# A change to a kernel

A Trainium2 kernel in raw Bass. Each change is traced through the code before it is run; then its result is given, and at the end why.

## The inputs

From the reference program:

~~~python
kernel_name = 'mk_recurrent_d2_jaxref_r4_2cc86b'
~~~

The reference program's inputs, by name, type and shape:

~~~text
L0_attn_hidden: float32 [8, 512, 256]
L0_attn_W_in: float32 [1024, 256]
L0_attn_conv_w: float32 [512, 1, 4]
L0_attn_conv_b: float32 [512]
L0_attn_Wx: float32 [96, 512]
L0_attn_Wdt: float32 [512, 64]
L0_attn_bdt: float32 [512]
L0_attn_A_log: float32 [512, 16]
L0_attn_D: float32 [512]
L0_attn_conv_w_b: float32 [512, 1, 4]
L0_attn_conv_b_b: float32 [512]
L0_attn_Wx_b: float32 [96, 512]
L0_attn_Wdt_b: float32 [512, 64]
L0_attn_bdt_b: float32 [512]
L0_attn_A_b_log: float32 [512, 16]
L0_attn_D_b: float32 [512]
L0_attn_W_out: float32 [256, 512]
L0_ffn_Wr: float32 [8, 256]
L0_ffn_br: float32 [8]
L0_ffn_Wl1: float32 [8, 256, 1024]
L0_ffn_bl1: float32 [8, 1024]
L0_ffn_Wl2: float32 [8, 512, 256]
L0_ffn_bl2: float32 [8, 256]
L0_ffn_biases_N: float32 [8]
L1_attn_ln1_g: float32 [256]
L1_attn_ln1_b: float32 [256]
L1_attn_wq: float32 [256, 256]
L1_attn_wk: float32 [256, 256]
L1_attn_wv: float32 [256, 256]
L1_attn_wo: float32 [256, 256]
L1_attn_ln2_g: float32 [256]
L1_attn_ln2_b: float32 [256]
L1_attn_cms_w1: float32 [3, 256, 1024]
L1_attn_cms_b1: float32 [3, 1024]
L1_attn_cms_w2: float32 [3, 1024, 256]
L1_attn_cms_b2: float32 [3, 256]
L1_ffn_W: float32 [256, 256]
L1_ffn_b: float32 [256]
L1_ffn_V_r: float32 [256, 32]
L1_ffn_C: float32 [256, 32]
~~~

## The kernel

This version passes the check below. Parts that the changes do not touch are left out, as marked.

~~~python
import concourse.bass as bass
from concourse import mybir
from contextlib import ExitStack
P = 128
NB, L, DM = 8, 512, 256
DI, NS, R, KC = 512, 16, 64, 4
NE, HE = 8, 512
NH, HD = 16, 16
LV, HID = 3, 1024
RX = R + 2 * NS
RC = 32
NC = L // P
TC = NB * NC
KD = DM // P
DB = DI // P
HB = HE // P
SEG = L + 1
EPS = 1e-5
RING = 2
HS = 4
TPB = -(-(2 * TC + NE - 1) // (NB * RING)) * RING
T0 = (TPB + 1) // 2
NT = TPB * (NB - 1) + T0
assert NT >= 2 * TC + NE - 1
CW = 0
CB = CW + 2 * DB * KC
BD = CB + 2 * DB
SD = BD + 2 * DB
AL = SD + 2 * DB
# ... lines 30 to 35 left out
class Chain:
    def __init__(self, eng, sem, base=0):
        self.eng, self.sem, self.base, self.n = eng, sem, base, 0
    def mark(self, ins):
        self.n += 1
        ins.then_inc(self.sem, 1)
    def link(self, ins):
        self.mark(ins)
        self.eng.wait_ge(self.sem, self.base + self.n)
def apart(eng, sem):
    eng.sem_inc(sem, 1)
def bass_mamba_moe_then_linear_attention_mlp(nc, x, w_inT, w_xT, w_dtT, w_outT, cols0, rows0, w_rT, wl1, bl1c, wl2, bl2,
# ... lines 48 to 51 left out
    ALU = mybir.AluOpType
    ACT = mybir.ActivationFunctionType
    AX = mybir.AxisListType.X
    def scratch(name, shape):
        return nc.dram_tensor(name, shape, f32, kind="Internal").ap()
# ... lines 57 to 64 left out
    with ctx:
        def sb(name, shape, dt=f32, where=ctx):
            return where.enter_context(nc.sbuf_tensor(name, shape, dt))
        def sem(name):
            return ctx.enter_context(nc.semaphore(name))
        bank = [ctx.enter_context(nc.psum_tensor(f"bank{i}", [P, 512], f32)) for i in range(8)]
# ... lines 71 to 76 left out
        def s0(name, shape, dt=f32):
            return sb(name, shape, dt, lay0)
# ... lines 79 to 82 left out
        cols = s0("cols", [P, NCOL0])
        held = s0("held", [P, TC * DM])
        xa = held[:, :].rearrange("p (c d) -> p c d", d=DM)
        def part(at, n, inner):
            return held[:, at:at + n].rearrange("p (k m) -> p k m", m=inner)
        N_W1, N_W2, N_YA = KD * 2 * HE, HB * DM, NC * DI
        assert RING * (N_W1 + N_W2) + N_YA <= TC * DM
        w_sem = sem("weights_in")
        N_W = 6
        placed, zeroed, grouped = sem("placed"), sem("zeroed"), sem("grouped")
        layR = ExitStack()
        with layR:
            def sr(name, shape, dt=f32):
                return sb(name, shape, dt, layR)
# ... lines 97 to 125 left out
            def _(sp):
# ... lines 127 to 139 left out
                sp.dma_start(w_in[:, :, :], w_inT.rearrange("(k p) m -> p k m", p=P)).then_inc(w_sem, 16)
                sp.dma_start(cols[:, :], cols0).then_inc(w_sem, 16)
                for d in range(2):
                    sp.dma_start(w_x[:, d, :, :], w_xT[d].rearrange("(k p) m -> p k m", p=P)).then_inc(w_sem, 16)
# ... lines 144 to 149 left out
            def _(pool):
                def step(ins):
                    count[0] += 1
                    ins.then_inc(g0, 1)
                    pool.wait_ge(g0, count[0])
                count = [0]
# ... lines 156 to 166 left out
            def _(act):
                for b in range(NB):
                    act.wait_ge(var0, b + 1)
                    nc.scalar.activation(sd[:, NC * b:NC * (b + 1)], rs[:, NC * b:NC * (b + 1)], ACT.Sqrt).then_inc(std0, 1)
                    for k in range(KD):
                        act.wait_ge(aT_ps, KD * b + k + 1)
                        if b >= 2 and k == 0:
                            act.wait_ge(aT_outs[b % 2], 16 * (b // 2))
                        nc.scalar.activation(xaT[b % 2][:, k, :], bank[2 * (b % 2) + k][:, :], ACT.Copy).then_inc(aT_ready, 1)
                act.wait_ge(shift, 1)
                nc.scalar.activation(ex[:, :, :], ex[:, :, :], ACT.Exp).then_inc(exped, 1)
            @blockR.vector
            def _(dve):
                ch = Chain(dve, v0)
                def tt(o, a, c, op):
                    ch.link(nc.vector.tensor_tensor(o, a, c, op))
                for b in range(NB):
# ... lines 184 to 190 left out
                    ch.link(last)
                    nc.vector.tensor_scalar(rs[:, cs[0]:cs[-1] + 1], mv[:, cs[0]:cs[-1] + 1, 1], EPS, None, ALU.add).then_inc(var0, 1)
                    dve.wait_ge(std0, b + 1)
                    ch.link(nc.vector.reciprocal(rs[:, cs[0]:cs[-1] + 1], sd[:, cs[0]:cs[-1] + 1]))
# ... lines 195 to 202 left out
                def over_chunks(row):
                    return row.rearrange("p (c e) -> p c e", c=1).broadcast_to(whole)
# ... lines 205 to 216 left out
                tt(m1[:, :, :], over_chunks(iota_e[:, :]), idxf[:, :, 1:2].broadcast_to(whole), ALU.is_equal)
                nc.vector.tensor_tensor(ms[:, :, :], m0[:, :, :], m1[:, :, :], ALU.add).then_inc(chosen, 1)
                dve.wait_ge(cnt_ps, 1)
                totals = bank[6][:, 0:TC * NE].rearrange("p (c e) -> p c e", e=NE)
# ... lines 221 to 243 left out
                ch.link(nc.vector.reduce_sum(ownf[:, :, :], own[:, :, :], axis=AX))
                ch.link(nc.vector.tensor_scalar(owner[:, :], ownf[:, :, 0], float(NE - 1), None, ALU.min))
                dve.wait_ge(exped, 1)
                ch.link(nc.vector.reduce_sum(red[:, :, :], ex[:, :, :], axis=AX))
                ch.link(nc.vector.reciprocal(red[:, :, :], red[:, :, :]))
                tt(ex[:, :, :], ex[:, :, :], red[:, :, :].broadcast_to(whole), ALU.mult)
                tt(tmp[:, :, :], ex[:, :, :], ms[:, :, :], ALU.mult)
                ch.link(nc.vector.reduce_sum(red[:, :, :], tmp[:, :, :], axis=AX))
                ch.link(nc.vector.reciprocal(red[:, :, :], red[:, :, :]))
                tt(ex[:, :, :], ex[:, :, :], red[:, :, :].broadcast_to(whole), ALU.mult)
                for k, m in enumerate((m0, m1)):
                    tt(tmp[:, :, :], m[:, :, :], ex[:, :, :], ALU.mult)
                    ch.link(nc.vector.reduce_sum(share[:, k, :].rearrange("p (c a) -> p c a", a=1), tmp[:, :, :], axis=AX))
            @blockR.tensor
            def _(pe):
                pe.wait_ge(g0, 7)
                pe.wait_ge(wr_in, 32)
                def scores(b):
                    for c in range(NC):
                        for k in range(KD):
                            last = nc.tensor.matmul(bank[7][:, (NC * b + c) * NE:(NC * b + c + 1) * NE],
                                                    xaT[b % 2][:, k, c * P:(c + 1) * P], w_r[:, k, :],
                                                    start=(k == 0), stop=(k == KD - 1))
                    return last
                for b in range(NB):
                    pe.wait_ge(xa_ready, b + 1)
                    for k in range(KD):
                        for c in range(NC):
                            last = nc.tensor.transpose(bank[2 * (b % 2) + k][:, c * P:(c + 1) * P],
                                                       xa[:, NC * b + c, k * P:(k + 1) * P], ident[:, :])
                        last.then_inc(aT_ps, 1)
                    pe.wait_ge(aT_ready, KD * (b + 1))
                    last = scores(b)
                last.then_inc(sc_ps, 1)
                pe.wait_ge(chosen, 1)
                flat = ms[:, :, :].rearrange("p c e -> p (c e)")
                nc.tensor.matmul(bank[5][:, 0:TC * NE], before[:, :], flat, start=True, stop=True)
                nc.tensor.matmul(bank[6][:, 0:TC * NE], ones[:, :], flat, start=True, stop=True).then_inc(cnt_ps, 1)
        with lay0:
            one_row = s0("one_row", [1, P])
            xnT = s0("xnT", [P, KD, L])
            xpad = s0("xpad", [P, DB, L + 2 * (KC - 1)])
            zs = s0("zs", [P, DB, L])
            xc = [s0(f"xc{i}", [P, DB, L]) for i in range(2)]
            dt = [s0(f"dt{i}", [P, DB, L]) for i in range(2)]
            u = [s0(f"u{i}", [P, DB, L]) for i in range(2)]
            xdT = s0("xdT", [R + 2 * NS, L])
            ct = [s0(f"ct{i}", [P, NC, NS]) for i in range(2)]
            bb = [s0(f"bb{i}", [P, 2, L]) for i in range(2)]
            dA = [s0(f"dA{i}", [P, DB, SEG]) for i in range(2)]
            hs = [s0(f"hs{i}", [P, DB, SEG]) for i in range(HS)]
            yacc = part(RING * (N_W1 + N_W2), N_YA, DI)
            ysum = s0("ysum", [P, DB, L])
            so = s0("so", [P, NC, DM])
            w1 = [part(i * N_W1, N_W1, 2 * HE) for i in range(RING)]
            w2 = [part(RING * N_W1 + i * N_W2, N_W2, DM) for i in range(RING)]
            b1 = [s0(f"b1_{i}", [P, 2 * HB]) for i in range(RING)]
            b2 = [s0(f"b2_{i}", [1, DM]) for i in range(RING)]
            xg = [s0(f"xg{i}", [P, DM]) for i in range(RING)]
            yg = [s0(f"yg{i}", [P, DM]) for i in range(RING)]
            xgT = s0("xgT", [P, KD, P])
            sa = s0("sa", [P, HB, P])
            hE = s0("hE", [P, HB, P])
            setup_v, setup_g, setup_a = sem("setup_v"), sem("setup_g"), sem("setup_a")
            xnT_in, p_ps, p_used = sem("xnT_in"), sem("prep_ps"), sem("prep_used")
            conv_chain, conv_done, xc_ready = sem("conv_chain"), sem("conv_done"), sem("xc_ready")
            b_stored, bb_in = sem("b_stored"), [sem("bb_in0"), sem("bb_in1")]
            a_chain, sp_done, dt_sum, u_ready = sem("a_chain"), sem("sp_done"), sem("dt_sum"), sem("u_ready")
            dA_ready, dBu_ready, scan_done = sem("dA_ready"), sem("dBu_ready"), sem("scan_done")
            hT_ready, hT_used, yb_ps = sem("hT_ready"), sem("hT_used"), sem("yb_ps")
            y_read, y_chain, y_ready, o_ps, so_ready, so_stored = (sem(n) for n in ("y_read", "y_chain", "y_ready", "o_ps", "so_ready", "so_stored"))
            e_in = [sem(f"expert_in{i}") for i in range(RING)]
            y_st = [sem(f"yg_stored{i}") for i in range(RING)]
            xgT_ps, xgT_ready, ab_ps, sa_ready, hE_ready, l2_ps, yg_ready = (
                sem(n) for n in ("xgT_ps", "xgT_ready", "ab_ps", "sa_ready", "hE_ready", "l2_ps", "yg_ready"))
            PREP = {n: [] for n in range(NS)}
            for k in range(DB):
                PREP[k].append(("proj", k))
                PREP[min(1 + k, 3)].append(("conv", k))
                PREP[6 + k].append(("dt", k))
            PREP[4] += [("gate z", 0)] + [("silu", k) for k in range(DB)]
            PREP[5].append(("xd", 0))
            PREP[9] += [("soft", 0), ("c", 0)]
            USE = {"proj": 0, "xd": 4, "dt": 5, "c": 9}
            def tile_pieces(d, none):
                out = {n: [] for n in range(NS)}
                for i in range(0 if none else T0 if d == 0 else TPB - T0):
                    for at, piece in enumerate(("x", "up", "gate", "down")):
                        out[3 * i + at].append((piece, i + d * T0))
                return out
            def units(b, last):
                for d in range(2):
                    yield d, 2 * b + d, tile_pieces(d, last and d == 1), not (last and d == 1)
            def batches(eng, body):
                body(0, False)
                with eng.Fori(0, NB - 2) as b:
                    body(b + 1, False)
                body(NB - 1, True)
            def later(number):
                return not (isinstance(number, int) and number == 0)
            block = lay0.enter_context(nc.Block())
            @block.sync
            def _(sp):
                def load_tile(t, i):
                    r = i % RING
                    e = sp.value_load(owner[0:1, bass.ds(t, 1)], min_val=0, max_val=NE - 1)
                    sp.dma_start(xg[r][:, :], xg_dram[bass.ds(t * P, P), :]).then_inc(e_in[r], 16)
                    sp.dma_start(w1[r][:, :, :], wl1[e].rearrange("(k p) h -> p k h", p=P)).then_inc(e_in[r], 16)
                    sp.dma_start(w2[r][:, :, :], wl2[e].rearrange("(k p) d -> p k d", p=P)).then_inc(e_in[r], 16)
                    sp.dma_start(b1[r][:, :], bl1c[e]).then_inc(e_in[r], 16)
                    sp.dma_start(b2[r][:, :], bl2[bass.ds(e, 1), :]).then_inc(e_in[r], 16)
                def load_pair(d, p):
                    sp.dma_start(bb[p % 2][:, :, :], b_dram[d, 2 * p:2 * p + 2, :].partition_broadcast(P)).then_inc(bb_in[p % 2], 16)
                def store_b(d, unit):
                    sp.wait_ge(p_used, 10 * unit + USE["xd"] + 1)
                    sp.dma_start(b_dram[d], xdT[R:R + NS, :]).then_inc(b_stored, 16)
                    sp.wait_ge(b_stored, 16 * (unit + 1))
                    apart(sp, idle)
                sp.dma_start(xnT[:, :, :], xnT_dram[0]).then_inc(xnT_in, 16)
                sp.sem_inc(so_stored, 16)
                for q in y_st:
                    sp.sem_inc(q, 16)
                store_b(0, 0)
                for p in range(2):
                    load_pair(0, p)
                sp.wait_ge(grouped, 16 * 2 * TC)
                for i in range(RING):
                    load_tile(i, i)
                sp.wait_ge(dBu_ready, 2)
                load_pair(0, 2)
                def body(b, last):
                    for d, unit, tiles, more in units(b, last):
                        for n in range(NS):
                            if n == 4 and d == 0 and later(b):
                                sp.wait_ge(so_ready, 2 * b)
                                sp.dma_start(s_dram[b - 1], so[:, :, :]).then_inc(so_stored, 16)
                            if n == 4 and d == 0 and not last:
                                sp.wait_ge(p_used, 10 * (unit + 1) + DB)
                                sp.dma_start(xnT[:, :, :], xnT_dram[b + 1]).then_inc(xnT_in, 16)
                            if n == 8 and more:
                                store_b(1 - d, unit + 1)
                            for piece, i in tiles[n]:
                                if piece == "down":
                                    t = TPB * b + i
                                    sp.wait_ge(yg_ready, t + 2)
                                    sp.dma_start(yg_dram[bass.ds(t * P, P), :], yg[i % RING][:, :]).then_inc(y_st[i % RING], 16)
                                    if not (last and i + RING >= T0):
                                        load_tile(t + RING, i)
                            if n % 2 == 0:
                                p = n // 2 + 3
                                if p < NS // 2 or more:
                                    sp.wait_ge(dBu_ready, NS * unit + n + 4)
                                    load_pair(d if p < NS // 2 else 1 - d, p % (NS // 2))
                batches(sp, body)
                sp.wait_ge(so_ready, 2 * NB)
# ... lines 399 to 403 left out
            def _(pool):
# ... lines 405 to 409 left out
                for c in range(TC):
                    for k in range(2):
                        nc.gpsimd.indirect_dma_start(
                            out=xg_dram, out_offset=bass.IndirectOffsetOnAxis(slot[:, k, c:c + 1], 0),
                            in_=xa[:, c, :], in_offset=None).then_inc(grouped, 16)
                def soft(d, unit, quarter):
                    h = slice(quarter % 2 * DB // 2, (quarter % 2 + 1) * DB // 2)
                    if quarter == 0:
                        pool.wait_ge(sp_done, unit + 1)
                    if quarter < 2:
                        nc.gpsimd.tensor_tensor(dt[d][:, h, :], dt[d][:, h, :], u[d][:, h, :], ALU.add).then_inc(dt_sum, 1)
                    else:
                        pool.wait_ge(dt_sum, 2 * unit + 2)
                        nc.gpsimd.tensor_tensor(u[d][:, h, :], dt[d][:, h, :], xc[d][:, h, :], ALU.mult).then_inc(u_ready, 1)
                def state(d, unit, n):
                    step = NS * unit + n
                    if n == 0:
                        pool.wait_ge(u_ready, 2 * unit + 2)
                    if n % 2 == 0:
                        pool.wait_ge(bb_in[n // 2 % 2], 16 * (4 * unit + n // 4 + 1))
                    if later(unit) or n >= HS:
                        pool.wait_ge(hT_ready, NC * (step - HS + 1))
                    row = bb[n // 2 % 2][:, n % 2:n % 2 + 1, :].broadcast_to([P, DB, L])
                    nc.gpsimd.tensor_tensor(hs[n % HS][:, :, 1:], u[d][:, :, :], row, ALU.mult).then_inc(dBu_ready, 1)
                def body(b, last):
                    for d, unit, _, more in units(b, last):
                        for n in range(NS):
                            state(d, unit, n)
                            if n >= NS - 2 and more:
                                for quarter in (0, 1) if n == NS - 2 else (2, 3):
                                    soft(1 - d, unit + 1, quarter)
                for quarter in range(4):
                    soft(0, 0, quarter)
                batches(pool, body)
            @block.scalar
            def _(act):
                act.wait_ge(w_sem, 16 * N_W)
                a_cols = cols[:, AL:AL + 2 * DB * NS]
                nc.scalar.activation(a_cols, a_cols, ACT.Exp).then_inc(setup_a, 1)
                act.sem_inc(yg_ready, 1)
                def output(b, h, at):
                    act.wait_ge(o_ps, 2 * b + h + 1)
                    nc.scalar.activation(so[:, 2 * h:2 * h + 2, :], bank[at][:, :].rearrange("p (c d) -> p c d", d=DM), ACT.Copy)\
                      .then_inc(so_ready, 1)
                def prepare(what, k, d, unit, b=0, first=False):
                    use = 10 * unit + USE.get(what, 0) + k
                    if what in USE:
                        act.wait_ge(p_ps, use + 1)
                    if what == "proj" and d == 1 and k == 0 and later(b):
                        act.wait_ge(y_ready, b)
                    if what == "proj":
                        if d == 0:
                            nc.scalar.activation(xpad[:, k, KC - 1:KC - 1 + L], bank[7][:, :], ACT.Copy).then_inc(p_used, 1)
                        else:
                            nc.scalar.activation(zs[:, k, :], bank[7][:, :], ACT.Copy).then_inc(p_used, 1)
                    elif what == "gate z":
                        if d == 1:
                            act.wait_ge(p_used, 10 * unit + DB)
                            nc.scalar.activation(zs[:, :, :], zs[:, :, :], ACT.Silu)
                    elif what == "silu":
                        act.wait_ge(conv_done, DB * unit + k + 1)
                        nc.scalar.activation(xc[d][:, k, :], u[d][:, k, :], ACT.Silu,
                                             bias=cols[:, CB + DB * d + k:CB + DB * d + k + 1]).then_inc(xc_ready, 1)
                    elif what == "xd":
                        if not first:
                            act.wait_ge(b_stored, 16 * unit)
                        nc.scalar.activation(xdT[:, :], bank[7][0:R + 2 * NS, :], ACT.Copy).then_inc(p_used, 1)
                    elif what == "c":
                        turned_c = bank[7][:, 0:NC * RX].rearrange("p (c n) -> p c n", n=RX)[:, :, R + NS:]
                        nc.scalar.activation(ct[d][:, :, :], turned_c, ACT.Copy)\
                          .then_inc(p_used, 1)
                    elif what == "dt":
                        bias = cols[:, BD + DB * d + k:BD + DB * d + k + 1]
                        nc.scalar.activation(dt[d][:, k, :], bank[7][:, :], ACT.Relu, bias=bias)
                        nc.scalar.activation(u[d][:, k, :], bank[7][:, :], ACT.Abs, bias=bias).then_inc(p_used, 1)
                        act.wait_ge(p_used, use + 1)
                        nc.scalar.activation(u[d][:, k, :], u[d][:, k, :], ACT.Exp, scale=-1.0).then_inc(a_chain, 1)
                    elif what == "soft":
                        act.wait_ge(a_chain, DB * unit + DB)
                        nc.scalar.activation(u[d][:, :, :], u[d][:, :, :], ACT.Ln, bias=1.0).then_inc(sp_done, 1)
                def state(d, unit, n):
                    step = NS * unit + n
                    if n == 0:
                        act.wait_ge(dt_sum, 2 * unit + 2)
                    act.wait_ge(scan_done, step + 1)
                    for k in range(DB):
                        at = AL + (d * DB + k) * NS + n
                        last = nc.scalar.activation(dA[n % 2][:, k, 1:], dt[d][:, k, :], ACT.Exp, scale=cols[:, at:at + 1])
                    last.then_inc(dA_ready, 1)
                def tile(piece, b, i):
                    t, r = TPB * b + i, i % RING
                    if piece == "x":
                        act.wait_ge(xgT_ps, t + 1)
                        nc.scalar.activation(xgT[:, :, :], bank[6][:, 0:DM].rearrange("p (k t) -> p k t", t=P), ACT.Copy)\
                          .then_inc(xgT_ready, 1)
                    elif piece == "up":
                        act.wait_ge(ab_ps, t + 1)
                        for m in range(HB):
                            last = nc.scalar.activation(sa[:, m, :], bank[4][:, m * P:(m + 1) * P], ACT.Silu, bias=b1[r][:, m:m + 1])
                        last.then_inc(sa_ready, 1)
                    elif piece == "down":
                        act.wait_ge(l2_ps, t + 1)
                        act.wait_ge(y_st[r], 16 * (TPB // RING * b + i // RING + 1))
                        nc.scalar.activation(yg[r][:, :], bank[5][:, 0:DM], ACT.Copy).then_inc(yg_ready, 1)
                def body(b, last):
                    for d, unit, tiles, more in units(b, last):
                        for n in range(NS):
                            if n + 3 < NS:
                                state(d, unit, n + 3)
                            elif more:
                                state(1 - d, unit + 1, n + 3 - NS)
                            for piece, i in sorted(tiles[n], key=lambda p: p[0] == "x"):
                                tile(piece, b, i)
                            if more:
                                for what, k in PREP[n]:
                                    prepare(what, k, 1 - d, unit + 1, b)
                            if d == 0 and n in (1, 2) and later(b):
                                if n == 1:
                                    act.wait_ge(so_stored, 16 * b)
                                output(b - 1, n - 1, 6)
                for n in range(NS):
                    for what, k in PREP[n]:
                        prepare(what, k, 0, 0, 0, True)
                act.wait_ge(setup_v, 1)
                for n in range(3):
                    state(0, 0, n)
                batches(act, body)
                act.wait_ge(so_stored, 16 * NB)
                for h in range(2):
                    output(NB - 1, h, h)
            @block.vector
            def _(dve):
                for i in range(2):
                    nc.vector.memset(dA[i][:, :, 0:1], 0.0).then_inc(scan_done, 1)
                nc.vector.memset(xpad[:, :, 0:KC - 1], 0.0).then_inc(hT_used, 1)
                nc.vector.memset(xpad[:, :, KC - 1 + L:], 0.0).then_inc(hT_used, 1)
                dve.sem_inc(hT_used, NC - 2)
                dve.wait_ge(hT_used, NC)
                dve.wait_ge(w_sem, 16 * N_W)
                dve.wait_ge(setup_a, 1)
                a_cols = cols[:, AL:AL + 2 * DB * NS]
                nc.vector.tensor_scalar(a_cols, a_cols, -1.0, None, ALU.mult).then_inc(setup_v, 1)
                def conv(k, d, unit):
                    if d == 0:
                        dve.wait_ge(p_used, 10 * unit + k + 1)
                    ch = Chain(dve, conv_chain, (DB * unit + k) * (KC - 1))
                    for t in range(KC):
                        at = t if d == 0 else 2 * (KC - 1) - t
                        tap = cols[:, CW + (d * DB + k) * KC + t:CW + (d * DB + k) * KC + t + 1]
                        src = xpad[:, k, at:at + L]
                        if t == 0:
                            ch.link(nc.vector.tensor_scalar(u[d][:, k, :], src, tap, None, ALU.mult))
                        else:
                            ins = nc.vector.scalar_tensor_tensor(out=u[d][:, k, :], in0=src, scalar=tap, in1=u[d][:, k, :],
                                                                 op0=ALU.mult, op1=ALU.add)
                            if t < KC - 1:
                                ch.link(ins)
                    ins.then_inc(conv_done, 1)
                def scan(d, unit, n):
                    step = NS * unit + n
                    dve.wait_ge(dA_ready, step + 1)
                    dve.wait_ge(dBu_ready, step + 1)
                    h, decay = (t[:, :, :].rearrange("p k l -> p (k l)") for t in (hs[n % HS], dA[n % 2]))
                    if d == 1:
                        h, decay = h[:, ::-1], decay[:, ::-1]
                    dve.wait_ge(scan_done, step + 2)
                    nc.vector.tensor_tensor_scan(h, decay, h, 0.0, ALU.mult, ALU.add).then_inc(scan_done, 1)
                def weigh(d, unit, n):
                    step = NS * unit + n
                    if n == 0:
                        dve.wait_ge(p_used, 10 * unit + USE["c"] + 1)
                    for c in range(NC):
                        dve.wait_ge(hT_ready, 4 * step + c + 1)
                        if c == 0:
                            dve.wait_ge(hT_used, 4 * step + 4)
                        if n == 0:
                            ins = nc.vector.tensor_scalar(yacc[:, c, :], bank[c][:, :], ct[d][:, c, n:n + 1], None, ALU.mult)
                        else:
                            ins = nc.vector.scalar_tensor_tensor(out=yacc[:, c, :], in0=bank[c][:, :], scalar=ct[d][:, c, n:n + 1],
                                                                 in1=yacc[:, c, :], op0=ALU.mult, op1=ALU.add)
                        ins.then_inc(hT_used, 1)
                def gate(b, i):
                    t, r = TPB * b + i, i % RING
                    dve.wait_ge(sa_ready, t + 1)
                    for m in range(HB):
                        last = nc.vector.scalar_tensor_tensor(out=hE[:, m, :], in0=bank[5][:, m * P:(m + 1) * P],
                                                              scalar=b1[r][:, HB + m:HB + m + 1], in1=sa[:, m, :],
                                                              op0=ALU.add, op1=ALU.mult)
                    last.then_inc(hE_ready, 1)
                def finish(d, unit, b):
                    dst = ysum if d == 0 else xc[1]
                    if d == 0 and later(b):
                        dve.wait_ge(o_ps, 2 * b)
                    for k in range(DB):
                        dve.wait_ge(yb_ps, DB * unit + k + 1)
                        last = nc.vector.scalar_tensor_tensor(
                            out=dst[:, k, :], in0=xc[d][:, k, :], scalar=cols[:, SD + DB * d + k:SD + DB * d + k + 1],
                            in1=bank[k][:, :], op0=ALU.mult, op1=ALU.add)
                    last.then_inc(y_read, 1)
                    if d == 0:
                        return
                    dve.wait_ge(y_read, unit + 1)
                    Chain(dve, y_chain, b).link(nc.vector.tensor_tensor(ysum[:, :, :], ysum[:, :, :], xc[1][:, :, :], ALU.add))
                    nc.vector.scalar_tensor_tensor(out=ysum[:, :, :], in0=ysum[:, :, :], scalar=0.5, in1=zs[:, :, :],
                                                   op0=ALU.mult, op1=ALU.mult).then_inc(y_ready, 1)
                def body(b, last):
                    for d, unit, tiles, more in units(b, last):
                        for n in range(NS):
# ... lines 618 to 625 left out
                            if more:
                                for what, k in PREP[n]:
                                    if what == "conv":
                                        conv(k, 1 - d, unit + 1)
                        finish(d, unit, b)
                for k in range(DB):
# ... lines 632 to 637 left out
            def _(pe):
                mm = nc.tensor.matmul
                pe.wait_ge(w_sem, 16 * N_W)
                pe.wait_ge(setup_g, HS + 1)
                def prepare(what, k, d, unit, b, first=False):
                    if what not in USE:
                        return
                    use = 10 * unit + USE[what] + k
                    if what == "proj":
                        if k == 0 and d == 0:
                            pe.wait_ge(xnT_in, 16 * (b + 1))
                        if not (first and k == 0):
                            pe.wait_ge(p_used, use)
                        at = (d * DB + k) * P
                        for j in range(KD):
                            last = mm(bank[7][:, :], w_in[:, j, at:at + P], xnT[:, j, :], start=(j == 0), stop=(j == KD - 1))
                    elif what == "xd":
                        pe.wait_ge(xc_ready, DB * unit + DB)
                        pe.wait_ge(p_used, use)
                        for j in range(DB):
                            last = mm(bank[7][0:R + 2 * NS, :], w_x[:, d, j, :], xc[d][:, j, :], start=(j == 0), stop=(j == DB - 1))
                    elif what == "c":
                        pe.wait_ge(p_used, use)
                        for c in range(NC):
                            last = nc.tensor.transpose(bank[7][:, c * RX:(c + 1) * RX], xdT[:, c * P:(c + 1) * P], ident[0:RX, 0:RX])
                    elif what == "dt":
                        pe.wait_ge(p_used, use)
                        last = mm(bank[7][:, :], w_dt[:, d, k * P:(k + 1) * P], xdT[0:R, :], start=True, stop=True)
                    last.then_inc(p_ps, 1)
                def output(h, at):
                    for c in range(2 * h, 2 * h + 2):
                        for k in range(DB):
                            last = mm(bank[at][:, DM * (c % 2):DM * (c % 2 + 1)], ysum[:, k, c * P:(c + 1) * P],
                                      w_out[:, k, :], start=(k == 0), stop=(k == DB - 1))
                    last.then_inc(o_ps, 1)
                def turn(unit, n):
                    step = NS * unit + n
                    pe.wait_ge(scan_done, step + 3)
                    for c in range(NC):
                        pe.wait_ge(hT_used, 4 * step + c + 1)
                        for k in range(DB):
                            last = nc.tensor.transpose(bank[c][:, k * P:(k + 1) * P], hs[n % HS][:, k, 1 + c * P:1 + (c + 1) * P],
                                                       ident[:, :])
                        last.then_inc(hT_ready, 1)
# ... lines 682 to 703 left out
                def body(b, last_batch):
                    for d, unit, tiles, more in units(b, last_batch):
# ... lines 706 to 721 left out
                        for k in range(DB):
                            if k == 0:
                                pe.wait_ge(hT_used, 4 * NS * (unit + 1) + 4)
                            for c in range(NC):
                                last = nc.tensor.transpose(bank[k][:, c * P:(c + 1) * P], yacc[:, c, k * P:(k + 1) * P], ident[:, :])
# ... lines 727 to 735 left out
        with lay1:
            def s1(name, shape, dt=f32):
                return sb(name, shape, dt, lay1)
            HM = HID // P
# ... lines 740 to 789 left out
            N_WA, N_WC = 7, 2
            BESIDE = {n: [] for n in range(LV * HM)}
# ... lines 792 to 802 left out
            def beside(stage1, stage2, a, m):
                for n in range(LV * HM):
                    if m is not None:
                        stage2(m, n // HM, n % HM)
                    if a is not None:
                        for piece, c in BESIDE[n]:
                            stage1(a, piece, c)
            def all_batches(eng, run):
                run(0, None)
                with eng.Fori(0, NB - 1) as i:
                    run(i + 1, i)
                run(None, NB - 1)
            block1 = lay1.enter_context(nc.Block())
            @block1.sync
            def _(sp):
                def load(b):
                    sp.dma_start(xin[:, :, :], x_v[b]).then_inc(xs_in, 16)
                    sp.dma_start(s_in[:, :, :], s_dram[b]).then_inc(xs_in, 16)
                def store(b):
                    sp.wait_ge(o_ready, b + 1)
                    sp.dma_start(out_v[b], ot[:, :, :]).then_inc(o_stored, 16)
                sp.sem_inc(o_stored, 16)
                load(0)
                for dst, src in ((wqkv_sb, wqkv), (wo_sb, wo), (wf_sb, w_fT), (vr_sb, v_r)):
                    sp.dma_start(dst[:, :, :], src.rearrange("(k p) m -> p k m", p=P)).then_inc(wa_sem, 16)
                sp.dma_start(cf_sb[:, :], c_fT).then_inc(wa_sem, 16)
                sp.dma_start(cols_sb[:, :], cols1).then_inc(wa_sem, 16)
                sp.dma_start(rows_sb[:, :, :], rows1.partition_broadcast(P)).then_inc(wa_sem, 16)
                sp.wait_ge(y_in, 16 * 2 * NC)
                for dst, src in ((cms1_sb, cms1), (cms2_sb, cms2)):
                    sp.dma_start(dst[:, :, :, :], src.rearrange("l (k p) m -> p l k m", p=P)).then_inc(wc_sem, 16)
                sp.wait_ge(head_read, 1)
                load(1)
# ... lines 836 to 843 left out
            def _(pool):
                def step(ins):
                    count[0] += 1
                    ins.then_inc(set1_g, 1)
                    pool.wait_ge(set1_g, count[0])
                def gather(b):
                    nc.gpsimd.tensor_copy(cur[:, :, :], slot[:, :, bass.ds(NC * b, NC)]).then_inc(cur_ready, 1)
                    pool.wait_ge(cur_ready, b + 1)
                    apart(pool, idle)
                    for c in range(NC):
                        for k, dst in enumerate((ya, yb)):
                            nc.gpsimd.indirect_dma_start(
                                out=dst[:, c, :], out_offset=None, in_=yg_dram,
                                in_offset=bass.IndirectOffsetOnAxis(cur[:, k, c:c + 1], 0)).then_inc(y_in, 16)
# ... lines 858 to 880 left out
            def _(act):
                act.wait_ge(wa_sem, 16 * N_WA)
                def col(i):
                    return cols_sb[:, i:i + 1]
                def stage1(a, piece, c):
                    if piece == "moe":
                        act.wait_ge(moe_sum, a + 1)
                        nc.scalar.activation(th[:, :, :], xh[:, :, :], ACT.Tanh, scale=0.5).then_inc(moe_tanh, 1)
                    elif piece.startswith("norm"):
                        act.wait_ge(var1, 3 * a + int(piece[4:]) + 1)
                        nc.scalar.activation(sd1[:, :], rs1[:, :], ACT.Sqrt).then_inc(std1, 1)
                    elif piece == "x":
# ... lines 893 to 896 left out
                        for k in range(KD):
                            act.wait_ge(bT_ps, 4 * a + KD + k + 1)
                            nc.scalar.activation(xmT[:, k, :], bank[2 + k][:, :], ACT.Copy).then_inc(bT_ready, 1)
                    elif piece == "q":
                        for k in range(KD):
                            act.wait_ge(qk_ps, 4 * a + k + 1)
                            nc.scalar.activation(qT[:, k, :], bank[k][:, :], ACT.Copy).then_inc(q_ready, 1)
                    elif piece == "k":
                        for k in range(KD):
# ... lines 906 to 911 left out
                    elif piece == "f":
                        act.wait_ge(f_ps, a + 1)
                        nc.scalar.activation(fT[:, :], bank[0][0:RC, :], ACT.Copy).then_inc(f_ready, 1)
                    elif piece == "silu":
                        act.wait_ge(g_sum, a + 1)
                        nc.scalar.activation(th[:, :, :], gt[:, :, :], ACT.Tanh, scale=0.5).then_inc(g_tanh, 1)
                    elif piece == "state":
                        act.wait_ge(y_ps, NC * a + c + 1)
                        nc.scalar.activation(yt[:, c, :], bank[2][:, 0:DM], ACT.Copy).then_inc(yt_ready, 1)
                    elif piece == "yT":
                        for k in range(KD):
                            act.wait_ge(yT_ps, KD * a + k + 1)
                            nc.scalar.activation(yT[:, k, :], bank[k][:, :], ACT.Copy).then_inc(yT_ready, 1)
                    elif piece == "t2":
                        for k in range(KD):
# ... lines 927 to 929 left out
                def stage2(m, lv, h):
                    act.wait_ge(h_ps, HM * LV * m + HM * lv + h + 1)
                    nc.scalar.activation(gl[h % 2][:, :], bank[4 + h % 2][:, :], ACT.Gelu_apprx_tanh, bias=col(C1 + HM * lv + h))\
                      .then_inc(gl_ready, 1)
                    if h == HM - 1 and lv < LV - 1:
                        for k in range(KD):
                            act.wait_ge(l_ps, 2 * LV * m + 2 * lv + k + 1)
                            nc.scalar.activation(mT[lv + 1][:, k, :], bank[6 + k][:, :], ACT.Identity, bias=col(C2 + KD * lv + k))\
                              .then_inc(l_ready, 1)
                all_batches(act, lambda a, m: beside(stage1, stage2, a, m))
            @block1.vector
            def _(dve):
                dve.wait_ge(wa_sem, 16 * N_WA)
                dve.sem_inc(l_used, 1)
                def norm_head(src, ch):
                    for c in range(NC):
                        last = nc.vector.bn_stats(st1[:, c, :], src[:, c, :])
                    ch.link(last)
                    apart(dve, idle)
                    for c in range(NC):
                        last = nc.vector.bn_aggr(mv1[:, c, :], st1[:, c, :])
                    ch.link(last)
                    nc.vector.tensor_scalar(rs1[:, :], mv1[:, :, 1], EPS, None, ALU.add).then_inc(var1, 1)
                def norm_tail(dst, src, a, nth, ch):
                    dve.wait_ge(std1, 3 * a + nth + 1)
                    ch.link(nc.vector.reciprocal(rs1[:, :], sd1[:, :]))
                    for c in range(NC):
                        last = nc.vector.tensor_scalar(dst[:, c, :], src[:, c, :], mv1[:, c, 0:1], rs1[:, c:c + 1],
                                                       ALU.subtract, ALU.mult)
                    return last
                def pair(h):
                    return slice(2 * h, 2 * h + 2)
                def wide(i):
                    return bank[i][:, :].rearrange("p (c d) -> p c d", d=DM)
                def stage1(a, piece, c, ch):
                    if piece == "moe":
# ... lines 966 to 977 left out
                        ch.link(nc.vector.scalar_tensor_tensor(out=xh[:, :, :], in0=xh[:, :, :], scalar=0.5, in1=s_in[:, :, :],
                                                               op0=ALU.mult, op1=ALU.mult))
                        nc.vector.tensor_tensor(x1s[:, :, :], xin[:, :, :], xh[:, :, :], ALU.add).then_inc(head_read, 1)
                        dve.wait_ge(head_read, a + 1)
                        apart(dve, idle)
# ... lines 983 to 998 left out
                    elif piece in ("first", "intra", "state"):
# ... lines 1000 to 1004 left out
                        if piece == "state":
                            dve.wait_ge(m_ps, (NC - 1) * a + nxt)
                            nc.vector.tensor_tensor(Ms[:, :, :], bank[3][:, 0:DM].rearrange("p (k m) -> p k m", m=P), hmask[:, :, :],
                                                    ALU.mult).then_inc(m_ready, 1)
                        for r in rs:
                            dve.wait_ge(s_ps, 4 * NC * a + 4 * nxt + r + 1)
                            if r == 0 and nxt >= 1:
                                dve.wait_ge(y_ps, NC * a + nxt)
                            nc.vector.tensor_tensor(sm[:, r, :, :], bank[r % 2][:, :].rearrange("p (h q) -> p h q", q=P), mask[:, :, :],
                                                    ALU.mult).then_inc(sm_ready, 1)
                    elif piece == "silu":
                        dve.wait_ge(g_tanh, a + 1)
# ... lines 1017 to 1031 left out
                def run(a, m):
# ... lines 1033 to 1035 left out
                    if m is not None:
                        dve.wait_ge(o_stored, 16 * (m + 1))
                        apart(dve, idle)
                        for h in range(2):
                            dve.wait_ge(l_ps, 2 * LV * m + 2 * (LV - 1) + h + 1)
                            nc.vector.scalar_tensor_tensor(out=ot[:, pair(h), :], in0=wide(6 + h), scalar=0.5, in1=go[:, pair(h), :],
                                                           op0=ALU.mult, op1=ALU.mult).then_inc(chain2 if h else idle, 1)
                        dve.wait_ge(chain2, m + 1)
                        dve.sem_inc(l_used, 1)
                        nc.vector.tensor_tensor(ot[:, :, :], ot[:, :, :], xo[:, :, :], ALU.add).then_inc(o_ready, 1)
                        dve.wait_ge(o_ready, m + 1)
                        if a is None:
# ... lines 1048 to 1054 left out
            def _(pe):
                mm = nc.tensor.matmul
                pe.wait_ge(wa_sem, 16 * N_WA)
                def turn(src, at, done):
                    for k in range(KD):
                        for c in range(NC):
                            last = nc.tensor.transpose(bank[at + k][:, c * P:(c + 1) * P], src[:, c, k * P:(k + 1) * P], ident[:, :])
                        last.then_inc(done, 1)
                def scores(a, c, rs):
                    cs = slice(c * P, (c + 1) * P)
                    for r in rs:
                        if c >= 1 or r >= 2:
                            pe.wait_ge(sm_ready, 4 * NC * a + 4 * c + r - 1)
                        for h in range(4):
                            k, o = h // 2, h % 2
                            last = mm(bank[r % 2][:, h * P:(h + 1) * P], kT[o][32 * r:32 * r + 32, k, cs], qT[32 * r:32 * r + 32, k, cs],
                                      start=True, stop=True)
                        last.then_inc(s_ps, 1)
                def values(a, c, rs):
                    for r in rs:
                        pe.wait_ge(sm_ready, 4 * NC * a + 4 * c + r + 1)
                        for h in range(4):
                            head = 8 * (h // 2) + 2 * r + h % 2
                            last = mm(bank[2][:, head * HD:(head + 1) * HD], sm[:, r, h, :], kv[:, c, DM + head * HD:DM + (head + 1) * HD],
                                      start=(c == 0 and r == 0 and h == 0), stop=(r == 3 and h == 3), skip_group_check=True)
                    return last
                def stage1(a, piece, c):
# ... lines 1082 to 1085 left out
                    elif piece in ("q", "k"):
                        at = 0 if piece == "q" else 2
                        pe.wait_ge(bT_ready, 4 * a + 2 + at)
                        for m in range(at, at + KD):
                            for k in range(KD):
                                last = mm(bank[m][:, :], wqkv_sb[:, k, m * P:(m + 1) * P], hT[:, k, :], start=(k == 0), stop=(k == KD - 1))
                            last.then_inc(qk_ps, 1)
                    elif piece in ("kv01", "kv23"):
                        pe.wait_ge(q_ready, 6 * a + (2 if piece == "kv01" else 6))
                        for c in (0, 1) if piece == "kv01" else (2, 3):
                            for k in range(KD):
# ... lines 1097 to 1148 left out
                def up(m, lv, h):
                    if h == 0 and lv == 0:
                        pe.wait_ge(m_in, KD * m + KD)
                    elif h == 0:
                        pe.wait_ge(l_ready, 2 * (LV - 1) * m + 2 * lv)
                    for k in range(KD):
                        last = mm(bank[4 + h % 2][:, :], cms1_sb[:, lv, k, h * P:(h + 1) * P], mT[lv][:, k, :],
                                  start=(k == 0), stop=(k == KD - 1))
                    last.then_inc(h_ps, 1)
# ... lines 1158 to 1195 left out
def kernel(**inputs):
# ... lines 1197 to 1202 left out
    def columns(v):
        return v.reshape(-1, P).T
    def pair(name, back):
        return a[f0[0] + name], a[f0[0] + back]
# ... lines 1207 to 1226 left out
    args = [nc.dram_tensor(k, v.shape, _mybir.dt.from_np(v.dtype), kind="ExternalInput").ap() for k, v in arrays.items()]
    args.append(nc.dram_tensor("out", (NB, L, DM), _mybir.dt.float32, kind="ExternalOutput").ap())
# ... lines 1229 to 1232 left out
~~~

## The check

Each version is built for the chip and then run in the instruction-level simulator with its race detector on. The run must end, and the outputs must be finite and agree with the reference within bounds. A version can fail by a data race, a semaphore race, a deadlock, NaN or inf, wrong values, a read of memory that it has not written, or a refusal by the build. The simulator fills memory that was never written with NaN and refuses most reads of bytes that still belong to an earlier tile.

## Change 1, to the kernel above

~~~diff
--- before.py
+++ after.py
@@ -306,6 +306,7 @@
             hE = s0("hE", [P, HB, P])
             setup_v, setup_g, setup_a = sem("setup_v"), sem("setup_g"), sem("setup_a")
             xnT_in, p_ps, p_used = sem("xnT_in"), sem("prep_ps"), sem("prep_used")
+            tap_done = sem("tap_done")
             conv_chain, conv_done, xc_ready = sem("conv_chain"), sem("conv_done"), sem("xc_ready")
             b_stored, bb_in = sem("b_stored"), [sem("bb_in0"), sem("bb_in1")]
             a_chain, sp_done, dt_sum, u_ready = sem("a_chain"), sem("sp_done"), sem("dt_sum"), sem("u_ready")
@@ -325,6 +326,9 @@
             PREP[5].append(("xd", 0))
             PREP[9] += [("soft", 0), ("c", 0)]
             USE = {"proj": 0, "xd": 4, "dt": 5, "c": 9}
+            def tapped(k, d, t):
+                at = t if d == 0 else 2 * (KC - 1) - t
+                return xpad[:, k, at:at + L], cols[:, CW + (d * DB + k) * KC + t:CW + (d * DB + k) * KC + t + 1]
             def tile_pieces(d, none):
                 out = {n: [] for n in range(NS)}
                 for i in range(0 if none else T0 if d == 0 else TPB - T0):
@@ -447,6 +451,7 @@
                 a_cols = cols[:, AL:AL + 2 * DB * NS]
                 nc.scalar.activation(a_cols, a_cols, ACT.Exp).then_inc(setup_a, 1)
                 act.sem_inc(yg_ready, 1)
+                act.wait_ge(hT_used, 2)
                 def output(b, h, at):
                     act.wait_ge(o_ps, 2 * b + h + 1)
                     nc.scalar.activation(so[:, 2 * h:2 * h + 2, :], bank[at][:, :].rearrange("p (c d) -> p c d", d=DM), ACT.Copy)\
@@ -462,6 +467,13 @@
                             nc.scalar.activation(xpad[:, k, KC - 1:KC - 1 + L], bank[7][:, :], ACT.Copy).then_inc(p_used, 1)
                         else:
                             nc.scalar.activation(zs[:, k, :], bank[7][:, :], ACT.Copy).then_inc(p_used, 1)
+                    elif what == "conv":
+                        if d == 0:
+                            act.wait_ge(p_used, 10 * unit + k + 1)
+                        if k == 0 and not (isinstance(unit, int) and unit < 2):
+                            act.wait_ge(dBu_ready, NS * (unit - 1))
+                        src, tap = tapped(k, d, 0)
+                        nc.scalar.activation(u[d][:, k, :], src, ACT.Copy, scale=tap).then_inc(tap_done, 1)
                     elif what == "gate z":
                         if d == 1:
                             act.wait_ge(p_used, 10 * unit + DB)
@@ -543,27 +555,21 @@
                     nc.vector.memset(dA[i][:, :, 0:1], 0.0).then_inc(scan_done, 1)
                 nc.vector.memset(xpad[:, :, 0:KC - 1], 0.0).then_inc(hT_used, 1)
                 nc.vector.memset(xpad[:, :, KC - 1 + L:], 0.0).then_inc(hT_used, 1)
+                dve.wait_ge(hT_used, 2)
                 dve.sem_inc(hT_used, NC - 2)
-                dve.wait_ge(hT_used, NC)
                 dve.wait_ge(w_sem, 16 * N_W)
                 dve.wait_ge(setup_a, 1)
                 a_cols = cols[:, AL:AL + 2 * DB * NS]
                 nc.vector.tensor_scalar(a_cols, a_cols, -1.0, None, ALU.mult).then_inc(setup_v, 1)
                 def conv(k, d, unit):
-                    if d == 0:
-                        dve.wait_ge(p_used, 10 * unit + k + 1)
-                    ch = Chain(dve, conv_chain, (DB * unit + k) * (KC - 1))
-                    for t in range(KC):
-                        at = t if d == 0 else 2 * (KC - 1) - t
-                        tap = cols[:, CW + (d * DB + k) * KC + t:CW + (d * DB + k) * KC + t + 1]
-                        src = xpad[:, k, at:at + L]
-                        if t == 0:
-                            ch.link(nc.vector.tensor_scalar(u[d][:, k, :], src, tap, None, ALU.mult))
-                        else:
-                            ins = nc.vector.scalar_tensor_tensor(out=u[d][:, k, :], in0=src, scalar=tap, in1=u[d][:, k, :],
-                                                                 op0=ALU.mult, op1=ALU.add)
-                            if t < KC - 1:
-                                ch.link(ins)
+                    dve.wait_ge(tap_done, DB * unit + k + 1)
+                    ch = Chain(dve, conv_chain, (DB * unit + k) * (KC - 2))
+                    for t in range(1, KC):
+                        src, tap = tapped(k, d, t)
+                        ins = nc.vector.scalar_tensor_tensor(out=u[d][:, k, :], in0=src, scalar=tap, in1=u[d][:, k, :],
+                                                             op0=ALU.mult, op1=ALU.add)
+                        if t < KC - 1:
+                            ch.link(ins)
                     ins.then_inc(conv_done, 1)
                 def scan(d, unit, n):
                     step = NS * unit + n
~~~

### Trace

1. The diff, hunk by hunk.
- A semaphore `tap_done` is added.
- A helper `tapped(k, d, t)` returns the `xpad` slice and the `cols` tap.
- ScalarE setup gains `act.wait_ge(hT_used, 2)`.
- ScalarE `prepare` gains a "conv" arm: it waits on `p_used` (d=0) and `dBu_ready` (k=0, unit >= 2), writes `u[d][:, k, :]` from `xpad`, and increments `tap_done`.
- VectorE setup replaces `wait_ge(hT_used, NC)` after the `sem_inc` by `wait_ge(hT_used, 2)` before it.
- VectorE `conv` drops tap 0 and its `p_used` wait, waits on `tap_done`, and uses a `conv_chain` stride of KC-2.

2. Operand legality. The new instruction is `activation(u[d][:, k, :], src, ACT.Copy, scale=tap)`: SBUF in, SBUF out, fp32, 128 partitions, 512 elements, with a [P,1] scale. The Trainium skill's ScalarE page gives `func(scale * in + bias)` with immediate or per-partition pointer operands, and says Copy is in every table set. The kernel already passes a pointer scale to Exp. Copy has its own operand handling in the compiler, which leaves a small doubt, but no printed rule forbids a pointer scale. The result is in * tap, the same as the removed multiply.

3. Setup counts on `hT_used`. The two memsets raise it to 2. VectorE waits for 2 and then adds NC-2 = 2, giving 4. Could ScalarE's wait for 2 be met by the `sem_inc` instead of a memset? No: the `sem_inc` now comes after VectorE's own wait for 2. Both memsets are complete when ScalarE passes. PE's first waits are 1..4, and `weigh` at step 0 waits `4 * step + 4` = 4 before its first increment. The removed wait for NC protected the pads, and the wait for 2 does that now.

4. Pads and bounds. `xpad` is 512+6 = 518 wide. For d=0, t=0 reads columns 0..511, with pad 0..2. For d=1, t=0 gives at=6 and reads 6..517, with pad 515..517. Both pads are behind step 3, and the middle is written by the "proj" Copy. The `cols` taps come by DMA behind `w_sem`, which ScalarE waits for; the region at AL that is changed later is disjoint.

5. Program order in PREP. PREP[1] = conv 0, proj 1; PREP[2] = conv 1, proj 2; PREP[3] = conv 2, proj 3, conv 3. For unit 0, conv 0 waits `p_used` >= 1, supplied by proj 0 at n=0. Conv 2 waits 3, supplied by proj 2. Conv 3 waits 4, supplied by proj 3 just before it. No wait asks for a later ScalarE instruction. For a middle unit 6, conv 0 waits 61, and proj 0 supplies it. For d=1, no wait is made, but ScalarE already waited for 10*(unit-1)+k+1 in the previous even unit, so its own `xpad` writes are complete.

6. VectorE reading `xpad` without `p_used`. For d=0, `tap_done` >= DB*unit+k+1 follows a ScalarE instruction that itself waited for the `xpad` write, so the order passes through. For d=1, the previous unit's convs already established it. Does the next even unit's proj overwrite `xpad` too early? The silu pieces in PREP[4] wait `conv_done` >= DB*unit+k+1 on ScalarE, before that proj. The last VectorE tap has then read, and ScalarE's tap 0 read came before it through `tap_done`.

7. Does the new ScalarE write to `u[d]` race Pool, which reads `u[d]` in `state` for unit-2? Pool's step s raises `dBu_ready` to s+1, and VectorE's scan waits `step + 1`. The last read of unit-2 is step 16*(unit-2)+15, so the count is 16*(unit-1) = `NS * (unit - 1)`. Unit 2 waits 16, and unit 15 waits 224. Units 0 and 1 have no earlier reader, and the test skips only these. Loop values are not ints, so they wait. Pool's `soft` reads and writes of `u` precede those states through `u_ready`. The k=1..3 writes follow the same wait on the engine. That closes the overwrite.

8. Other `u[d]` writers. VectorE's old conv writes and ScalarE's silu, Abs, Exp and Ln for unit-2 precede Pool's reads through `conv_done`, `a_chain` and `sp_done`. In the new unit, VectorE waits `tap_done` before tap 1 reads and writes `u`, and links taps 1 and 2. Tap 3 increments `conv_done`. The tap 0 to tap 1 dependency across engines is covered by a completion increment on the instruction itself.

9. `conv_chain` values. Links per conv: t=1 and t=2, so 2. The base is (DB*unit+k)*2: k=0 waits 1,2; k=1 waits 3,4; unit 1, k=0 has base 8 and waits 9,10; unit 15, k=3 has base 126 and waits 127,128. These agree with KC-2. `tap_done` ends at 64, one per conv, all from ScalarE's in-order queue.

10. Can the `dBu_ready` wait stall ScalarE? It sits at n=1 of unit-1, after `state(d, unit-1, 4)`, which waited `scan_done` >= 16*(unit-1)+5. Two initial memsets make that mean scan 2 of unit-1 is done, so its dBu is too. The wait is already met.

11. Deadlock through `tap_done`. At iteration n, VectorE's conv now needs ScalarE's PREP[n], behind `state(n+3)`, which needs scan n+1. The VectorE body lines that order scan and conv are left out. The old conv 3 at n=3 for d=0 needed `p_used` from proj 3 in PREP[3], behind `state(6)`, which needs scan 4 = n+1. So the passing loop has scan n+1 done before conv at n=3. If the left-out loop is uniform in n, scan 2 precedes conv at n=1 and scan 3 precedes it at n=2.

12. Could tiles break that inference? 2*TC+NE-1 = 71, so TPB = 10 and T0 = 5, with five tiles in each unit that has `more`. At n=1, ScalarE's "up" waits `ab_ps` from PE, fed by `xgT_ready` at n=0. At n=3, "down" waits `l2_ps`, fed by the gate at n=2; old conv 3 stood behind that already. PE's tile order is left out, but the inputs named are from earlier trips.

13. For d=1 convs, VectorE formerly waited for nothing from ScalarE. In the d=0 loop, ScalarE also has `output(b-1, 0)` at n=1, after conv 0 and before conv 1. It needs `so_stored` >= 16*b, from the initial increment and batches 1..b-1, and `o_ps` fed by VectorE's earlier `finish`. Proj with d=1 waits `y_ready` >= b, also from an earlier `finish`. Neither needs VectorE past its present conv.

14. Startup. VectorE does its memsets first, so ScalarE's new wait clears. ScalarE issues Exp (`setup_a`) before that wait, so VectorE's `setup_a` wait clears. The initial conv calls lie in left-out lines; taps 0..3 are issued by ScalarE before its silu waits on `conv_done`, so the handoff runs forward.

15. Weighing. The riskiest new access is ScalarE's write to `u[d]` against Pool's reads, closed by `act.wait_ge(dBu_ready, NS * (unit - 1))`. The new tap read of the pads is closed by the wait for `hT_used` 2 placed before the `sem_inc`. What remains is the unseen VectorE order, inferred in step 11, and Copy with a pointer scale. The forecast is that the version passes.

Verdict before the run: it passes the check (chance of passing: 90 in 100).

### Result

The version passed the check.

## Why change 1 passed

A near version failed with a data race:

~~~text
RaceCondition: Single-core race (core 0)
READ(xpad) without proper synchronization with prior op WRITE(xpad) which is DVE instruction #225, but this READ is only synchronized with DVE instructions through #222.
Prior Instruction I-3754 : DVE Memset out=[dt.float32@xpad_set:[[2072, 128], [518, 4], [1, 3]]] mode=Const constant=0  update:S[hT_used]++1
Current Instruction I-2487 : ACT Activation wait:S[prep_used]>=1 out=[dt.float32@u0_set:[[2048, 128], [1, 512]]] in=[dt.float32@xpad_set:[[2072, 128], [1, 512]], 0, dt.float32@cols_set:[[184, 128], [1, 1]], 0] func=ActivationFunctionType.Copy  update:S[tap_done]++1
~~~

From that version to this one:

~~~diff
--- before.py
+++ after.py
@@ -452,4 +452,5 @@
                 nc.scalar.activation(a_cols, a_cols, ACT.Exp).then_inc(setup_a, 1)
                 act.sem_inc(yg_ready, 1)
+                act.wait_ge(hT_used, 2)
                 def output(b, h, at):
                     act.wait_ge(o_ps, 2 * b + h + 1)
~~~

Moving tap 0 to ScalarE makes ScalarE read the zero pads of `xpad`, which VectorE memsets. Before the change VectorE did both, and its `dve.wait_ge(hT_used, NC)` stood between them.

ScalarE's wait on `p_used` covers only its own Copy into the middle of `xpad`. Neither `w_sem` nor `p_used` says anything about the memsets. The line that keeps the read right is `act.wait_ge(hT_used, 2)`, the only line in which the near version differs. Without it the detector names DVE Memset I-3754, which updates `hT_used`, against ACT Activation I-2487. I-2487 waits only for `prep_used` >= 1, updates `tap_done`, and is ordered with VectorE only through #222, while the memset is #225. That is conv 0 of unit 0. The message prints no start offset, but by the code this read covers columns 0..511 of `xpad`, so the memset it meets is the left pad, columns 0..2.

The count 2 proves both pads because `dve.wait_ge(hT_used, 2)` now precedes `dve.sem_inc(hT_used, NC - 2)`: only the two memsets can raise the semaphore to 2. This comes from the code; the message does not speak of the `sem_inc`.

The other new hazard, ScalarE overwriting `u[d]` while Pool reads it, is closed by `act.wait_ge(dBu_ready, NS * (unit - 1))`. `tap_done` orders tap 0 before VectorE's tap 1.

The trace in hindsight. The forecast was right. Steps 3 and 4 decide it: `hT_used` reaches 2 only through the memsets, and both pads stand behind it. Step 7's count, 16 * (unit - 1), recounts correctly, with 224 for unit 15.

Step 8 is false in listing "ScalarE's silu" among the `u[d]` writers: silu reads `u[d]` and writes `xc[d]`. Step 14 is false in "taps 0..3 are issued by ScalarE": ScalarE issues only tap 0, for k = 0..3, and VectorE issues taps 1 to 3. Neither alters the outcome.

Steps 11, 12 and 14 rested partly on left-out VectorE and PE lines. The pass settles, for the build and simulator, the missing deadlock and Copy with a pointer scale; the chip was not run.

To carry over. When a read moves to another engine, list every writer of the bytes it covers, including one-time pad memsets, and check that the new engine is ordered after each. If it waits on a shared semaphore, check that no plain `sem_inc` can reach that count first.
